# A change to a kernel

A Trainium2 kernel in Tile for eight cores. Each change is traced through the code before it is run; then its result is given, and at the end why.

## The inputs

From the reference program:

~~~python
kernel_name = 'mk_adj_ffn_d1_adj_r2_41131b'
~~~

The reference program's inputs, by name, type and shape, before any split over the cores:

~~~text
x: bfloat16 [1354, 256]
adj: bfloat16 [1354, 1354]
L0_gnn_W_sa: bfloat16 [256, 256]
L0_gnn_a_sa: bfloat16 [1, 512]
L0_gnn_W_gcnb: bfloat16 [256, 256]
L0_gnn_b_gcnb: bfloat16 [256]
L0_gnn_Wa: bfloat16 [1, 512]
L0_gnn_ba: bfloat16 [1]
L0_gnn_Wb: bfloat16 [1, 512]
L0_gnn_bb: bfloat16 [1]
L0_ffn_gate_w: bfloat16 [256, 16]
L0_ffn_routing_bias: bfloat16 [16]
L0_ffn_w1: bfloat16 [16, 256, 1365]
L0_ffn_w2: bfloat16 [16, 256, 1365]
L0_ffn_w3: bfloat16 [16, 1365, 256]
L0_ffn_sw1: bfloat16 [256, 1365]
L0_ffn_sw2: bfloat16 [256, 1365]
L0_ffn_sw3: bfloat16 [1365, 256]
~~~

## The kernel

This version passes the check below. Parts that the changes do not touch are left out, as marked.

~~~python
import concourse.bass as bass
from concourse import mybir
from concourse.masks import make_identity
BF = mybir.dt.bfloat16
F32 = mybir.dt.float32
ALU = mybir.AluOpType
ACT = mybir.ActivationFunctionType
AX = mybir.AxisListType
N, D, H, E = 1354, 256, 1365, 16
NT, LAST = 11, 74
OWN, HALF = 170, 85
HT = [128] * 10 + [85]
S, HS, NP, BIG, DUM = 216, 108, 5, 16384.0, 1360
TAB = DUM + S
FL = 340
PL = 256 + 16 + 4
U32, I32 = mybir.dt.uint32, mybir.dt.int32
ET = mybir.EngineType
def input_shard_spec():
    return {}
def kernel(tc, ins, outs):
    nc = tc.nc
    out = outs[0]
    x, adj = ins["x"], ins["adj"]
    with tc.sbuf_pool(name="const", bufs=1) as cp, \
         tc.sbuf_pool(name="work", bufs=2) as wp, \
         tc.sbuf_pool(name="wts", bufs=1) as wt:
        xa = cp.tile([128, NT, D], BF, name="xa")
# ... lines 29 to 33 left out
        xo = cp.tile([HALF, 2, D], BF, name="xo")
        nc.scalar.dma_start(out=xo[:], in_=x[bass.ds(start, OWN), :].rearrange("(h p) d -> p h d", p=HALF))
        ao = cp.tile([HALF, 2, N], BF, name="ao")
        nc.scalar.dma_start(out=ao[:], in_=adj[bass.ds(start, OWN), :].rearrange("(h p) d -> p h d", p=HALF))
        wsa = cp.tile([128, 2, D], BF, name="wsa")
        nc.scalar.dma_start(out=wsa[:], in_=ins["L0_gnn_W_sa"].rearrange("(k p) d -> p k d", p=128))
        prow = cp.tile([12, 128], BF, name="prow")
        for i, nm in enumerate(("L0_gnn_a_sa", "L0_gnn_Wa", "L0_gnn_Wb")):
            nc.sync.dma_start(out=prow[4 * i:4 * i + 4, :], in_=ins[nm].rearrange("o (k p) -> (o k) p", p=128))
        wgc = cp.tile([128, 2, D], BF, name="wgc")
        nc.sync.dma_start(out=wgc[:], in_=ins["L0_gnn_W_gcnb"].rearrange("(k p) d -> p k d", p=128))
        bgc = cp.tile([HALF, D], BF, name="bgc")
        nc.sync.dma_start(out=bgc[:], in_=ins["L0_gnn_b_gcnb"].rearrange("(o d) -> o d", o=1).to_broadcast([HALF, D]))
        bab = cp.tile([HALF, 2], BF, name="bab")
        nc.sync.dma_start(out=bab[:, 0:1], in_=ins["L0_gnn_ba"].rearrange("(o d) -> o d", o=1).to_broadcast([HALF, 1]))
        nc.sync.dma_start(out=bab[:, 1:2], in_=ins["L0_gnn_bb"].rearrange("(o d) -> o d", o=1).to_broadcast([HALF, 1]))
        gw = cp.tile([128, 2, E], BF, name="gw")
        nc.sync.dma_start(out=gw[:], in_=ins["L0_ffn_gate_w"].rearrange("(k p) e -> p k e", p=128))
        rb = cp.tile([HALF, E], BF, name="rb")
        nc.sync.dma_start(out=rb[:], in_=ins["L0_ffn_routing_bias"].rearrange("(o d) -> o d", o=1).to_broadcast([HALF, E]))
        ident = cp.tile([128, 128], BF, name="ident")
        make_identity(nc, ident[:])
        ident32 = cp.tile([128, 128], F32, name="ident32")
        nc.vector.tensor_copy(out=ident32[:], in_=ident[:])
        mhalf = cp.tile([128, 13], F32, name="mhalf")
        nc.vector.memset(mhalf[:], -0.5)
        ones = cp.tile([128, 128], BF, name="ones")
        nc.vector.memset(ones[:], 1.0)
        st = cp.tile([128, 13, 6], F32, name="st")
        nc.vector.memset(st[:], 1.0)
        W = []
        for j in range(3):
            W.append((wt.tile([128, 2, H], BF, name=f"w1_{j}"), wt.tile([128, 2, H], BF, name=f"w2_{j}"), wt.tile([128, 11, D], BF, name=f"w3_{j}")))
        W += W[0:3]
        def load_expert(j, e, behind=None):
# ... lines 69 to 77 left out
            if behind is not None:
                for d, b in zip(ds[:3], [behind] + ds):
                    tc.add_manual_dep(d.ins, b.ins.name, mybir.DependencyInfo(mybir.DependencyClass.Sync, mybir.DependencyReason.DATA), reason="rows first")
# ... lines 81 to 83 left out
        ohs = cp.tile([128, NP, E], F32, name="ohs")
        offs = cp.tile([128, NP], F32, name="offs")
        gio = cp.tile([128, 8, 3], F32, name="gio")
        nc.gpsimd.iota(gio[:], pattern=[[1, 8], [8, 3]], base=0, channel_multiplier=0, allow_small_or_imprecise_dtypes=True)
        g3 = cp.tile([128, 3], F32, name="g3")
        nc.vector.tensor_copy(out=g3[:], in_=gio[:, bass.ds(pid, 1), :].rearrange("p o j -> p (o j)"))
        eio = cp.tile([128, E], F32, name="eio")
        nc.gpsimd.iota(eio[:], pattern=[[1, E]], base=0, channel_multiplier=0, allow_small_or_imprecise_dtypes=True)
        eoh = cp.tile([128, 2, E], F32, name="eoh")
        nc.gpsimd.iota(eoh[:], pattern=[[-1, 2], [1, E]], base=0, channel_multiplier=0, allow_small_or_imprecise_dtypes=True)
        c2 = cp.tile([128, 1], F32, name="c2")
# ... lines 95 to 97 left out
        iof = cp.tile([128, S], F32, name="iof")
        nc.gpsimd.iota(iof[:], pattern=[[1, S]], base=0, channel_multiplier=0, allow_small_or_imprecise_dtypes=True)
        iob = cp.tile([128, S], BF, name="iob")
        nc.vector.tensor_copy(out=iob[:], in_=iof[:])
        one16 = cp.tile([128, E], F32, name="one16")
        nc.vector.memset(one16[:], 1.0)
        ndum = cp.tile([HS, 2], F32, name="ndum")
        nc.gpsimd.iota(ndum[:], pattern=[[-HS, 2]], base=-DUM, channel_multiplier=-1, allow_small_or_imprecise_dtypes=True)
        onesm = cp.tile([HALF, 128], BF, name="onesm")
        nc.vector.memset(onesm[:], 1.0)
        um = cp.tile([HALF, 128], BF, name="um")
        nc.vector.memset(um[:], 1.0)
        nc.gpsimd.affine_select(out=um[:], in_=um[:], pattern=[[1, 128]], compare_op=ALU.is_gt, fill=0.0, base=0, channel_multiplier=-1)
        valid = cp.tile([HALF, 16], BF, name="valid")
# ... lines 112 to 114 left out
        mine = cp.tile([HALF, 2, PL], BF, name="mine")
        auf = cp.tile([HALF, 2, 2], F32, name="auf")
# ... lines 117 to 121 left out
        M = cp.tile([HALF, 17, E], BF, name="M")
        nc.vector.memset(M[:, 16, :], 0.0)
        tab = nc.dram_tensor("tab", [TAB, PL], BF)
        acc = nc.dram_tensor("acc", [TAB, D], BF)
        zero = cp.tile([HALF, 4, PL], BF, name="zero")
# ... lines 127 to 130 left out
        nc.sync.dma_start(out=tab[DUM:TAB, :].rearrange("(p k) d -> p k d", k=3), in_=zero[:72, 0:3, :])
        gp = tc.psum_pool(name="gp", bufs=1)
        with gp as gp:
            rows = [128] * 10 + [LAST]
            rr = cp.tile([128, 13], F32, name="rr")
            nbs = cp.tile([128, 13], F32, name="nbs")
            def norm_consts(st, rr, nbs, lo, hi, p=128):
                n = hi - lo
                dd = wp.tile([128, 13], F32, tag="ln_d")
                sm = wp.tile([128, 13], F32, tag="ln_s")
                vv = wp.tile([128, 13], F32, tag="ln_v")
                nc.vector.tensor_tensor(out=dd[:p, :n], in0=st[:p, lo:hi, 1], in1=st[:p, lo:hi, 4], op=ALU.subtract)
                nc.vector.tensor_tensor(out=vv[:p, :n], in0=st[:p, lo:hi, 2], in1=st[:p, lo:hi, 5], op=ALU.add)
                nc.vector.scalar_tensor_tensor(out=dd[:p, :n], in0=dd[:p, :n], scalar=64.0, in1=dd[:p, :n], op0=ALU.mult, op1=ALU.mult)
                nc.vector.tensor_tensor(out=vv[:p, :n], in0=vv[:p, :n], in1=dd[:p, :n], op=ALU.add)
                nc.vector.tensor_scalar(out=vv[:p, :n], in0=vv[:p, :n], scalar1=1.0 / D, scalar2=1e-5, op0=ALU.mult, op1=ALU.add)
                nc.gpsimd.tensor_tensor(out=rr[:p, lo:hi], in0=vv[:p, :n], in1=mhalf[:p, :n], op=ALU.pow)
                nc.vector.tensor_tensor(out=sm[:p, :n], in0=st[:p, lo:hi, 1], in1=st[:p, lo:hi, 4], op=ALU.add)
                nc.vector.scalar_tensor_tensor(out=nbs[:p, lo:hi], in0=sm[:p, :n], scalar=-0.5, in1=rr[:p, lo:hi], op0=ALU.mult, op1=ALU.mult)
            def normalize(eng, out, src, k, r, rr=rr, nbs=nbs):
                if eng is nc.scalar:
                    nc.scalar.activation(out=out, in_=src, func=ACT.Identity, scale=rr[:r, k:k + 1], bias=nbs[:r, k:k + 1])
                else:
                    eng.tensor_scalar(out=out, in0=src, scalar1=rr[:r, k:k + 1], scalar2=nbs[:r, k:k + 1], op0=ALU.mult, op1=ALU.add)
            xn = cp.tile([128, NT, D], BF, name="xn")
            xno = cp.tile([HALF, 2, D], BF, name="xno")
            for k in range(3):
                nc.vector.bn_stats(out=st[:, 2 + k, :], in_=xa[:, k, :])
            for h in range(2):
                nc.vector.bn_stats(out=st[:HALF, h, :], in_=xo[:, h, :])
            for k in range(3, 6):
                nc.vector.bn_stats(out=st[:, 2 + k, :], in_=xa[:, k, :])
            norm_consts(st, rr, nbs, 0, 8)
            for k in range(6, NT):
                nc.vector.bn_stats(out=st[:rows[k], 2 + k, :], in_=xa[:rows[k], k, :])
            for h in range(2):
                normalize(nc.vector, xno[:, h, :], xo[:, h, :], h, HALF)
            norm_consts(st, rr, nbs, 8, 13)
            pv = gp.tile([128, 512], F32, name="pv")
            nc.vector.memset(pv[:, 0:32], 0.0)
            pvb = gp.tile([128, 12], BF, tag="tr", bufs=3)
            nc.tensor.transpose(pvb[:], prow[:], ident[:12, :12])
            cols = cp.tile([128, 3, 2, 2], BF, name="cols")
            nc.vector.tensor_copy(out=cols[:].rearrange("p a b c -> p (a b c)"), in_=pvb[:])
            pw = gp.tile([128, 2, D], BF, tag="tr", bufs=3)
# ... lines 176 to 178 left out
            wT = cp.tile([128, 2, D], BF, name="wT")
            nc.scalar.copy(out=wT[:], in_=pw[:])
            for k in range(2):
                for q in range(2):
                    nc.tensor.matmul(pv[:, 2 * k:2 * k + 2], lhsT=wT[:, q, k * 128:(k + 1) * 128], rhs=cols[:, 0, :, q], start=(q == 0), stop=(q == 1))
            vb = cp.tile([128, 2, 2], BF, name="vb")
            nc.vector.tensor_copy(out=vb[:].rearrange("p k s -> p (k s)"), in_=pv[:, 0:4])
            vlb = cp.tile([128, 2, 128], BF, name="vlb")
            nc.vector.tensor_copy(out=vlb[:], in_=vb[:, :, 0:1].to_broadcast([128, 2, 128]))
            xT0 = cp.tile([128, 2 * NT, 128], BF, name="xT0")
            for g in range(3):
                pt = gp.tile([128, 8, 128], BF, tag="tr", bufs=3)
                n = 8 if g < 2 else 6
                for i in range(n):
                    k, q = divmod(8 * g + i, 2)
# ... lines 194 to 196 left out
                if g == 2:
                    nc.scalar.copy(out=xT0[:, 20:22, :LAST], in_=pt[:, 4:6, :LAST])
            aT = cp.tile([128, NT, OWN], BF, name="aT")
            for ks in (range(0, 5), range(5, 10), range(10, 11)):
                pt = gp.tile([128, 5, 2, 86], BF, tag="tr", bufs=3)
                n, r = len(ks), rows[ks[0]]
                for k in ks:
                    for h in range(2):
                        nc.tensor.transpose(pt[:r, k - ks[0], h, :HALF], ao[:, h, k * 128:k * 128 + r], ident[:HALF, :HALF])
                ev = nc.vector.tensor_copy if ks[0] == 5 else nc.scalar.copy
                ev(out=aT[:r, ks[0]:ks[0] + n, :].rearrange("p k (h i) -> p k h i", h=2), in_=pt[:r, :n, :, :HALF])
            xoT = cp.tile([128, 2, OWN], BF, name="xoT")
            pt = gp.tile([128, 2, 2, 86], BF, tag="tr", bufs=3)
            for k in range(2):
                for h in range(2):
                    nc.tensor.transpose(pt[:, k, h, :HALF], xno[:, h, k * 128:(k + 1) * 128], ident[:HALF, :HALF])
            nc.vector.tensor_copy(out=xoT[:].rearrange("p k (h i) -> p k h i", h=2), in_=pt[:, :, :, :HALF])
            psl = gp.tile([128, OWN], F32, name="psl")
            for k in range(2):
                nc.tensor.matmul(psl[:], lhsT=vlb[:, k, :], rhs=xoT[:, k, :], start=(k == 0), stop=(k == 1))
            for k in range(2):
                nc.tensor.matmul(pv[:, 4:5], lhsT=ones[:], rhs=vb[:, k, 1:2], start=(k == 0), stop=(k == 1))
            vs = cp.tile([128, 1], F32, name="vs")
            nc.vector.tensor_copy(out=vs[:], in_=pv[:, 4:5])
            sr = cp.tile([128, NT], F32, name="sr")
            psr = pv[:, 16:32]
            for lo, hi in ((0, 6), (6, NT)):
                for k in range(lo, hi):
                    for q in range(2):
                        nc.tensor.matmul(psr[:rows[k], k:k + 1], lhsT=xT0[:, 2 * k + q, :rows[k]], rhs=vb[:, q, 1:2], start=(q == 0), stop=(q == 1))
                nc.vector.tensor_tensor(out=sr[:, lo:hi], in0=psr[:, lo:hi], in1=rr[:, 2 + lo:2 + hi], op=ALU.mult)
                nc.vector.scalar_tensor_tensor(out=sr[:, lo:hi], in0=nbs[:, 2 + lo:2 + hi], scalar=vs[:], in1=sr[:, lo:hi], op0=ALU.mult, op1=ALU.add)
            for k in range(NT):
                normalize(nc.scalar if k in (0, 2, 4) else nc.vector, xn[:rows[k], k, :], xa[:rows[k], k, :], 2 + k, rows[k])
            sc = cp.tile([128, NT, OWN], F32, name="sc")
            ex = cp.tile([128, NT, OWN], BF, name="ex")
            eT = cp.tile([128, NT, OWN], BF, name="eT")
            for lo, hi in ((0, 3), (3, 6), (6, 9), (9, 10), (10, 11)):
                r = rows[lo]
                for k in range(lo, hi):
                    nc.scalar.activation(out=sc[:r, k, :], in_=psl[:r], func=ACT.Identity, bias=sr[:r, k:k + 1])
                nc.vector.scalar_tensor_tensor(out=sc[:r, lo:hi, :], in0=sc[:r, lo:hi, :], scalar=0.01, in1=sc[:r, lo:hi, :], op0=ALU.mult, op1=ALU.max)
                nc.scalar.activation(out=ex[:r, lo:hi, :], in_=sc[:r, lo:hi, :], func=ACT.Exp, scale=-1.0)
                nc.vector.scalar_tensor_tensor(out=eT[:r, lo:hi, :], in0=aT[:r, lo:hi, :], scalar=0.0, in1=ex[:r, lo:hi, :], op0=ALU.not_equal, op1=ALU.mult)
            gT = cp.tile([128, 2, OWN], BF, name="gT")
            hT0 = cp.tile([128, 2, OWN], BF, name="hT0")
            for mat, dst, nm in ((aT, gT, "pag"), (eT, hT0, "peg")):
                pg2 = gp.tile([128, 2, OWN], F32, name=nm)
                for q in range(2):
                    for k in range(NT):
                        nc.tensor.matmul(pg2[:, q, :], lhsT=xn[:rows[k], k, q * 128:(q + 1) * 128], rhs=mat[:rows[k], k, :], start=(k == 0), stop=(k == NT - 1))
                nc.scalar.copy(out=dst[:], in_=pg2[:])
            pm = gp.tile([HALF, 64], F32, name="pm")
            for h in range(2):
                hs = slice(h * HALF, (h + 1) * HALF)
                for k in range(4):
                    nc.tensor.matmul(pm[:, 2 * h:2 * h + 2], lhsT=(gT[:, k, hs] if k < 2 else xoT[:, k - 2, hs]), rhs=cols[:, 1:3].rearrange("p a b c -> p a (b c)")[:, :, k], start=(k == 0), stop=(k == 3))
            for h in range(2):
                for k in range(NT):
                    nc.tensor.matmul(pm[:, 8 + h:9 + h], lhsT=eT[:rows[k], k, h * HALF:(h + 1) * HALF], rhs=ones[:rows[k], 0:1], start=(k == 0), stop=(k == NT - 1))
            pb = gp.tile([HALF, 2, D], F32, tag="tr", bufs=3)
            for h in range(2):
                for k in range(2):
                    nc.tensor.matmul(pb[:, h, :], lhsT=gT[:, k, h * HALF:(h + 1) * HALF], rhs=wgc[:, k, :], start=(k == 0), stop=(k == 1))
            pa = gp.tile([HALF, 2, D], F32, tag="tr", bufs=3)
            for h in range(2):
                for k in range(2):
                    nc.tensor.matmul(pa[:, h, :], lhsT=hT0[:, k, h * HALF:(h + 1) * HALF], rhs=wsa[:, k, :], start=(k == 0), stop=(k == 1))
            g = cp.tile([HALF, 2, 2], F32, name="g")
            nc.vector.tensor_tensor(out=g[:], in0=pm[:, 0:4].rearrange("p (h c) -> p h c", c=2), in1=bab[:].unsqueeze(1).to_broadcast([HALF, 2, 2]), op=ALU.add)
            nc.scalar.activation(out=g[:], in_=g[:], func=ACT.Tanh, scale=0.5)
            nc.vector.tensor_scalar(out=g[:], in0=g[:], scalar1=0.5, scalar2=0.5, op0=ALU.mult, op1=ALU.add)
            den = cp.tile([HALF, 2], F32, name="den")
            nc.vector.tensor_scalar(out=den[:], in0=pm[:, 8:10], scalar1=1e-5, scalar2=None, op0=ALU.add)
            nc.vector.reciprocal(out=den[:], in_=den[:])
            nc.vector.tensor_tensor(out=den[:], in0=den[:], in1=g[:, :, 0], op=ALU.mult)
            x5 = cp.tile([HALF, 2, D], F32, name="x5")
            nc.vector.tensor_scalar(out=x5[:], in0=xo[:], scalar1=0.5, scalar2=None, op0=ALU.add)
            zb = cp.tile([HALF, 2, D], F32, name="zb")
            nc.vector.tensor_tensor(out=zb[:], in0=pb[:], in1=bgc[:].unsqueeze(1).to_broadcast([HALF, 2, D]), op=ALU.add)
            y = cp.tile([HALF, 2, D], F32, name="y")
            xn2 = cp.tile([HALF, 2, D], F32, name="xn2")
            w = cp.tile([HALF, 2, E], F32, name="w")
            st2 = cp.tile([HALF, 2, 6], F32, name="st2")
            rr2 = cp.tile([HALF, 2], F32, name="rr2")
            nbs2 = cp.tile([HALF, 2], F32, name="nbs2")
            for h in range(2):
                nc.scalar.activation(out=zb[:, h, :], in_=zb[:, h, :], func=ACT.Identity, scale=g[:, h, 1:2])
            for h in range(2):
                nc.vector.scalar_tensor_tensor(out=zb[:, h, :], in0=pa[:, h, :], scalar=den[:, h:h + 1], in1=zb[:, h, :], op0=ALU.mult, op1=ALU.add)
                nc.scalar.activation(out=zb[:, h, :], in_=zb[:, h, :], func=ACT.Tanh, scale=0.5)
                nc.vector.scalar_tensor_tensor(out=y[:, h, :], in0=zb[:, h, :], scalar=0.5, in1=x5[:, h, :], op0=ALU.mult, op1=ALU.add)
                nc.vector.bn_stats(out=st2[:, h, :], in_=y[:, h, :])
            norm_consts(st2, rr2, nbs2, 0, 2, HALF)
            normalize(nc.vector, xn2[:, 0, :], y[:, 0, :], 0, HALF, rr2, nbs2)
            normalize(nc.scalar, xn2[:, 1, :], y[:, 1, :], 1, HALF, rr2, nbs2)
            xT = cp.tile([128, 2, OWN], BF, name="xT")
            xT32 = cp.tile([128, 2, OWN], F32, name="xT32")
            pt = gp.tile([128, 2, OWN], F32, tag="tr", bufs=3)
            for h in range(2):
                for k in range(2):
                    nc.tensor.transpose(pt[:, k, h * HALF:(h + 1) * HALF], xn2[:, h, k * 128:(k + 1) * 128], ident32[:HALF, :HALF])
            nc.vector.tensor_copy(out=xT32[:], in_=pt[:])
            nc.scalar.copy(out=xT[:], in_=pt[:])
            gw32 = cp.tile([128, 2, E], F32, name="gw32")
            nc.gpsimd.tensor_copy(out=gw32[:], in_=gw[:])
            for h in range(2):
                for k in range(2):
                    nc.tensor.matmul(pm[:, 16 + E * h:16 + E * (h + 1)], lhsT=xT32[:, k, h * HALF:(h + 1) * HALF], rhs=gw32[:, k, :], start=(k == 0), stop=(k == 1))
            lg = cp.tile([HALF, 2, E], F32, name="lg")
            nc.vector.tensor_tensor(out=lg[:], in0=pm[:, 16:48].rearrange("p (h e) -> p h e", e=E), in1=rb[:].unsqueeze(1).to_broadcast([HALF, 2, E]), op=ALU.add)
            m8 = cp.tile([HALF, 2, 8], F32, name="m8")
            for h in range(2):
                nc.vector.max(out=m8[:, h, :], in_=lg[:, h, :])
            exg = cp.tile([HALF, 2, E], F32, name="exg")
            nc.vector.tensor_tensor(out=exg[:], in0=lg[:], in1=m8[:, :, 0:1].to_broadcast([HALF, 2, E]), op=ALU.subtract)
            last_exp = nc.scalar.activation(out=exg[:], in_=exg[:], func=ACT.Exp)
            nc.vector.tensor_tensor(out=lg[:], in0=lg[:], in1=m8[:, :, 3:4].to_broadcast([HALF, 2, E]), op=ALU.is_ge)
            nc.vector.tensor_tensor(out=exg[:], in0=exg[:], in1=lg[:], op=ALU.mult)
            sm = cp.tile([HALF, 2], F32, name="sm")
            nc.vector.reduce_sum(out=sm[:], in_=exg[:], axis=AX.X)
            nc.vector.reciprocal(out=sm[:], in_=sm[:])
            nc.gpsimd.tensor_copy(out=mine[:, :, 0:D], in_=xn2[:])
            nc.vector.tensor_tensor(out=mine[:, :, D:D + E], in0=exg[:], in1=sm[:].unsqueeze(2).to_broadcast([HALF, 2, E]), op=ALU.mult)
        pp = tc.psum_pool(name="ps", bufs=2)
        man = tc.manual_schedule(engines={ET.PE, ET.DVE, ET.Activation, ET.Pool})
        with pp as pp, man:
            every = cp.tile([HALF, 8, 2, PL], BF, name="every")
# ... lines 325 to 329 left out
            nc.sync.dma_start(out=tab[0:DUM, :].rearrange("(s p) d -> p s d", p=HALF), in_=ev)
            def steps(gen, n=100):
                for _ in range(n):
                    if next(gen, True):
                        break
            def ffn_a(j, xt, n, fill=iter(()), per=0, hooks={}):
                w1, w2, w3 = W[j]
                hT = wp.tile([128, 11, S], BF, tag="hT")
                for t0 in range(0, 11, 2):
                    ts = list(range(t0, min(t0 + 2, 11)))
                    m, nt = HT[t0], len(ts)
                    pa = pp.tile([128, 2, S], F32, tag="a")
                    pb = pp.tile([128, 2, S], F32, tag="b")
# ... lines 343 to 346 left out
                    sg = wp.tile([128, 2, S], F32, tag="sg", bufs=2)
# ... lines 348 to 352 left out
            def ffn_b(j, hT, n, h):
                w3 = W[j][2]
                r = n // 2
                po = pp.tile([128, D], F32, tag="o")
                for t in range(11):
                    m = HT[t]
                    nc.tensor.matmul(po[:r], lhsT=hT[:m, t, h * r:(h + 1) * r], rhs=w3[:m, t, :], start=(t == 0), stop=(t == 10))
                return po
            yb = cp.tile([HALF, 2, D], BF, name="yb")
            hTs = ffn_a(0, xT, OWN)
            nc.vector.scalar_tensor_tensor(out=M[:, 0:16, :], in0=ev[:, :, D:D + E], scalar=0.0, in1=valid[:].unsqueeze(2).to_broadcast([HALF, 16, E]), op0=ALU.is_gt, op1=ALU.mult)
            prk = pp.tile([128, 17, E], F32, tag="tr")
# ... lines 365 to 367 left out
            Z = cp.tile([HALF, 16, E], F32, name="Z")
            nc.vector.scalar_tensor_tensor(out=Z[:], in0=prk[:HALF, 0:16, :], scalar=-BIG, in1=M[:, 0:16, :], op0=ALU.add, op1=ALU.mult)
            tot = cp.tile([128, E], F32, name="tot")
            nc.scalar.copy(out=tot[:], in_=prk[:, 16, :])
            eji = cp.tile([128, 3], I32, name="eji")
            def blocks():
                nb = cp.tile([128, E], F32, name="nb")
# ... lines 375 to 380 left out
                incl = cp.tile([128, E], F32, name="incl")
                nc.vector.tensor_tensor_scan(out=incl[:], data0=one16[:], data1=nb[:], initial=0.0, op0=ALU.mult, op1=ALU.add)
                yield
                excl = cp.tile([128, E], F32, name="excl")
# ... lines 385 to 387 left out
                lo = cp.tile([128, 3, E], F32, name="lo")
# ... lines 389 to 395 left out
                ej = cp.tile([128, 3], F32, name="ej")
# ... lines 397 to 402 left out
                b0 = cp.tile([128, 3], F32, name="b0")
# ... lines 404 to 412 left out
            def pick(j, eng):
                zs = wp.tile([HALF, 16, E], F32, tag="zs")
                eng.tensor_tensor(out=zs[:], in0=Z[:], in1=ohs[:HALF, j:j + 1, :].to_broadcast([HALF, 16, E]), op=ALU.mult)
                return zs
            def rows(j, zs):
                q = wp.tile([HALF, 16], F32, tag="q")
                nc.vector.reduce_sum(out=q[:], in_=zs[:], axis=AX.X)
                yield
                nc.vector.tensor_scalar(out=q[:], in0=q[:], scalar1=offs[:HALF, j:j + 1], scalar2=None, op0=ALU.add)
                pos[j]["q"] = q
                yield
            def index(j, pr, c, fetch):
                rs = wp.tile([HS, 2, c + 3], F32, tag="rs%d" % c)
                nc.vector.tensor_copy(out=rs[:], in_=pr[:])
                rid = wp.tile([HS, 2], F32, tag="rid")
                nc.vector.scalar_tensor_tensor(out=rid[:], in0=rs[:, :, c], scalar=float(HALF), in1=rs[:, :, c + 1], op0=ALU.mult, op1=ALU.add)
                dm = wp.tile([HS, 2], F32, tag="dm")
                nc.vector.scalar_tensor_tensor(out=dm[:], in0=rs[:, :, c + 2], scalar=-1.0, in1=ndum[:], op0=ALU.add, op1=ALU.mult)
                ri = wp.tile([HS, 2], I32, tag="ri", bufs=3)
                nc.vector.tensor_tensor(out=ri[:], in0=rid[:], in1=dm[:], op=ALU.add)
                pos[j].update(ri=ri, rs=rs)
                if fetch:
                    xg = wp.tile([HS, 2, PL], BF, tag="xg", bufs=3)
# ... lines 436 to 438 left out
            def onehot(j, zs, pool):
# ... lines 440 to 443 left out
                hh = wp.tile([HALF, 16, 2], F32, tag="hh")
                nc.vector.tensor_scalar(out=hh[:, :, 1], in0=q[:], scalar1=float(HS), scalar2=None, op0=ALU.is_ge)
                yield
                qi = wp.tile([HALF, 16], F32, tag="qi")
                nc.vector.scalar_tensor_tensor(out=qi[:], in0=hh[:, :, 1], scalar=-float(HS), in1=q[:], op0=ALU.mult, op1=ALU.add)
                A = wp.tile([HALF, 16, HS], BF, tag="A")
# ... lines 450 to 454 left out
                rb = wp.tile([HALF, 16, 2, 3], BF, tag="rb")
# ... lines 456 to 461 left out
            def locate(j):
                A, rb = pos[j]["A"], pos[j]["rb"]
                pr = pp.tile([HS, 2, 3], F32, tag="tr")
                for n, s in enumerate(pos[j]["order"]):
                    nc.tensor.matmul(pr[:].rearrange("p h c -> p (h c)"), lhsT=A[:, s, :], rhs=rb[:, s].rearrange("p h c -> p (h c)"), start=(n == 0), stop=(n == 15))
                index(j, pr, 0, True)
            def weights(j):
                w16 = pos[j]["xg"][:, :, D:D + E] if j else pos[j]["rs"][:, :, 0:E]
                wv = wp.tile([HS, 2, E], F32, tag="wv")
                nc.vector.tensor_tensor(out=wv[:], in0=w16, in1=ohs[:HS, j:j + 1, :].to_broadcast([HS, 2, E]), op=ALU.mult)
                ws = wp.tile([HS, 2], F32, tag="ws", bufs=3)
                nc.vector.reduce_sum(out=ws[:], in_=wv[:], axis=AX.X)
                pos[j].update(ws=ws, ys=wp.tile([HS, 2, D], BF, tag="ys", name="ys"))
            def flip(j):
                xg = pos[j]["xg"]
                xt = wp.tile([128, 2, S], BF, tag="xtg")
                pt = pp.tile([128, 2, S], BF, tag="tr")
                for h in range(2):
                    for k in range(2):
                        nc.tensor.transpose(pt[:, k, h * HS:(h + 1) * HS], xg[:, h, k * 128:(k + 1) * 128], ident[:HS, :HS])
                nc.scalar.copy(out=xt[:], in_=pt[:])
                return xt
            def put(j, h, po):
                ys, ri = pos[j]["ys"], pos[j]["ri"]
                nc.scalar.activation(out=ys[:, h, :], in_=po[:HS], func=ACT.Copy, scale=pos[j]["ws"][:, h:h + 1])
                d = nc.gpsimd.indirect_dma_start(out=acc[:, :], out_offset=bass.IndirectOffsetOnAxis(ap=ri[:, h:h + 1].bitcast(U32), axis=0), in_=ys[:, h, :], in_offset=None, compute_op=ALU.add)
                pos[j]["d%d" % h] = d
                if h:
                    tc.declare_no_dep(d.ins, pos[j]["d0"].ins, reason="disjoint rows")
# ... lines 491 to 495 left out
            P = wp.tile([HALF, 16, S], BF, tag="P", bufs=1)
# ... lines 497 to 499 left out
            px = [pp.tile([128, S], F32, tag="tr", name="px") for _ in range(2)]
# ... lines 501 to 507 left out
            xt = wp.tile([128, 2, S], BF, tag="xtg")
            nc.vector.tensor_copy(out=xt[:, 0, :], in_=px[0][:])
            nc.scalar.copy(out=xt[:, 1, :], in_=px[1][:])
            pos_s.append(ffn_b(0, hTs, OWN, 1))
            def load_dynamic(j):
                e = nc.values_load(eji[0:1, j - 2:j - 1], engines=[ET.SP], min_val=0, max_val=E - 1)
                load_expert(j + 1, e, pos[j - 1]["g"])
            def own():
                for h in range(2):
                    nc.vector.tensor_tensor(out=yb[:, h, :], in0=pos_s[h][:HALF], in1=y[:, h, :], op=ALU.add)
                nc.sync.dma_start(out=acc[bass.ds(pid * OWN, OWN), :].rearrange("(h p) d -> p h d", p=HALF), in_=yb[:])
            def first():
                steps(f1)
                locate(1)
            def zero_rows():
                pr = pp.tile([HS, 2, E + 3], F32, tag="tr")
                for h in range(2):
                    for s in range(16):
                        nc.tensor.matmul(pr[:, h, :], lhsT=P[:, s, h * HS:(h + 1) * HS], rhs=ev[:, s, D:D + E + 3], start=(s == 0), stop=(s == 15))
                index(0, pr, E, False)
# ... lines 528 to 554 left out
            gat = cp.tile([128, 8, FL], BF, name="gat")
            shard = cp.tile([128, FL], BF, name="shard")
# ... lines 557 to 568 left out
~~~

## The check

Each version is built for the chip and then run in the instruction-level simulator with its race detector on. The run must end, and the outputs must be finite and agree with the reference within bounds. A version can fail by a data race, a semaphore race, a deadlock, NaN or inf, wrong values, a read of memory that it has not written, or a refusal by the build. The simulator fills memory that was never written with NaN and refuses most reads of bytes that still belong to an earlier tile. Tile gives a tile its slot at its first write; tiles of one tag take their slots in the order in which the code first writes them, while other ready work may be reordered; a deadlock over slots is found when the kernel is built. The race detector takes semaphore waits and drains, with what follows from them, as order. Queue order serves between TensorE's matmuls and transposes, except in the row-tile case below; on another engine it does not order a compute instruction's write after an earlier compute instruction's read, whatever the distance. It also counts as data races, when nothing orders them, two engines on one PSUM bank and 32-partition quadrant, reads included; two matmuls from different row tiles of one tiling mode into one bank and quadrant; and two Pool instructions in which different Q7 cores both read or both write the same 16 partitions, the cores being counted from each operand's start partition. A wait on an engine's compute instruction covers its earlier compute instructions. Most reads of SBUF or PSUM bytes last written under another tensor's name are refused, padding included.

## Change 1, to the kernel above

~~~diff
--- before.py
+++ after.py
@@ -59,6 +59,8 @@
         nc.vector.memset(mhalf[:], -0.5)
         ones = cp.tile([128, 128], BF, name="ones")
         nc.vector.memset(ones[:], 1.0)
+        wz = cp.tile([128, 512], BF, name="wz")
+        nc.vector.memset(wz[:], 0.0)
         st = cp.tile([128, 13, 6], F32, name="st")
         nc.vector.memset(st[:], 1.0)
         W = []
@@ -130,14 +132,18 @@
         nc.sync.dma_start(out=acc[DUM:TAB, :].rearrange("(p k) d -> p k d", k=3), in_=zero[:72, 0:3, 0:D])
         nc.sync.dma_start(out=tab[DUM:TAB, :].rearrange("(p k) d -> p k d", k=3), in_=zero[:72, 0:3, :])
         gp = tc.psum_pool(name="gp", bufs=1)
-        with gp as gp:
+        man0 = tc.manual_schedule(engines={ET.PE, ET.DVE, ET.Activation, ET.Pool})
+        with gp as gp, man0:
             rows = [128] * 10 + [LAST]
+            idle = gp.tile([128, 512], F32, name="idle")
+            def warm(n):
+                for _ in range(n):
+                    nc.tensor.matmul(idle[:], lhsT=ones[:], rhs=wz[:], start=True, stop=True)
             rr = cp.tile([128, 13], F32, name="rr")
             nbs = cp.tile([128, 13], F32, name="nbs")
-            def norm_consts(st, rr, nbs, lo, hi, p=128):
+            def norm_a(st, rr, lo, hi, p=128):
                 n = hi - lo
                 dd = wp.tile([128, 13], F32, tag="ln_d")
-                sm = wp.tile([128, 13], F32, tag="ln_s")
                 vv = wp.tile([128, 13], F32, tag="ln_v")
                 nc.vector.tensor_tensor(out=dd[:p, :n], in0=st[:p, lo:hi, 1], in1=st[:p, lo:hi, 4], op=ALU.subtract)
                 nc.vector.tensor_tensor(out=vv[:p, :n], in0=st[:p, lo:hi, 2], in1=st[:p, lo:hi, 5], op=ALU.add)
@@ -145,6 +151,9 @@
                 nc.vector.tensor_tensor(out=vv[:p, :n], in0=vv[:p, :n], in1=dd[:p, :n], op=ALU.add)
                 nc.vector.tensor_scalar(out=vv[:p, :n], in0=vv[:p, :n], scalar1=1.0 / D, scalar2=1e-5, op0=ALU.mult, op1=ALU.add)
                 nc.gpsimd.tensor_tensor(out=rr[:p, lo:hi], in0=vv[:p, :n], in1=mhalf[:p, :n], op=ALU.pow)
+            def norm_b(st, rr, nbs, lo, hi, p=128):
+                n = hi - lo
+                sm = wp.tile([128, 13], F32, tag="ln_s")
                 nc.vector.tensor_tensor(out=sm[:p, :n], in0=st[:p, lo:hi, 1], in1=st[:p, lo:hi, 4], op=ALU.add)
                 nc.vector.scalar_tensor_tensor(out=nbs[:p, lo:hi], in0=sm[:p, :n], scalar=-0.5, in1=rr[:p, lo:hi], op0=ALU.mult, op1=ALU.mult)
             def normalize(eng, out, src, k, r, rr=rr, nbs=nbs):
@@ -154,39 +163,29 @@
                     eng.tensor_scalar(out=out, in0=src, scalar1=rr[:r, k:k + 1], scalar2=nbs[:r, k:k + 1], op0=ALU.mult, op1=ALU.add)
             xn = cp.tile([128, NT, D], BF, name="xn")
             xno = cp.tile([HALF, 2, D], BF, name="xno")
+            pv = gp.tile([128, 512], F32, name="pv")
+            nc.vector.memset(pv[:, 0:32], 0.0)
+            psr = pv[:, 16:32]
+            pm = pv[:HALF, 64:128]
+            warm(8)
             for k in range(3):
                 nc.vector.bn_stats(out=st[:, 2 + k, :], in_=xa[:, k, :])
-            for h in range(2):
-                nc.vector.bn_stats(out=st[:HALF, h, :], in_=xo[:, h, :])
-            for k in range(3, 6):
-                nc.vector.bn_stats(out=st[:, 2 + k, :], in_=xa[:, k, :])
-            norm_consts(st, rr, nbs, 0, 8)
-            for k in range(6, NT):
-                nc.vector.bn_stats(out=st[:rows[k], 2 + k, :], in_=xa[:rows[k], k, :])
-            for h in range(2):
-                normalize(nc.vector, xno[:, h, :], xo[:, h, :], h, HALF)
-            norm_consts(st, rr, nbs, 8, 13)
-            pv = gp.tile([128, 512], F32, name="pv")
-            nc.vector.memset(pv[:, 0:32], 0.0)
             pvb = gp.tile([128, 12], BF, tag="tr", bufs=3)
             nc.tensor.transpose(pvb[:], prow[:], ident[:12, :12])
-            cols = cp.tile([128, 3, 2, 2], BF, name="cols")
-            nc.vector.tensor_copy(out=cols[:].rearrange("p a b c -> p (a b c)"), in_=pvb[:])
             pw = gp.tile([128, 2, D], BF, tag="tr", bufs=3)
             for k in range(2):
                 for q in range(2):
                     nc.tensor.transpose(pw[:, q, k * 128:(k + 1) * 128], wsa[:, k, q * 128:(q + 1) * 128], ident[:])
             wT = cp.tile([128, 2, D], BF, name="wT")
             nc.scalar.copy(out=wT[:], in_=pw[:])
-            for k in range(2):
-                for q in range(2):
-                    nc.tensor.matmul(pv[:, 2 * k:2 * k + 2], lhsT=wT[:, q, k * 128:(k + 1) * 128], rhs=cols[:, 0, :, q], start=(q == 0), stop=(q == 1))
-            vb = cp.tile([128, 2, 2], BF, name="vb")
-            nc.vector.tensor_copy(out=vb[:].rearrange("p k s -> p (k s)"), in_=pv[:, 0:4])
-            vlb = cp.tile([128, 2, 128], BF, name="vlb")
-            nc.vector.tensor_copy(out=vlb[:], in_=vb[:, :, 0:1].to_broadcast([128, 2, 128]))
+            cols = cp.tile([128, 3, 2, 2], BF, name="cols")
+            nc.scalar.copy(out=cols[:].rearrange("p a b c -> p (a b c)"), in_=pvb[:])
+            for h in range(2):
+                nc.vector.bn_stats(out=st[:HALF, h, :], in_=xo[:, h, :])
+            for k in range(3, 6):
+                nc.vector.bn_stats(out=st[:, 2 + k, :], in_=xa[:, k, :])
             xT0 = cp.tile([128, 2 * NT, 128], BF, name="xT0")
-            for g in range(3):
+            def flip_x(g):
                 pt = gp.tile([128, 8, 128], BF, tag="tr", bufs=3)
                 n = 8 if g < 2 else 6
                 for i in range(n):
@@ -196,128 +195,193 @@
                 nc.scalar.copy(out=xT0[:, 8 * g:8 * g + nf, :], in_=pt[:, :nf, :])
                 if g == 2:
                     nc.scalar.copy(out=xT0[:, 20:22, :LAST], in_=pt[:, 4:6, :LAST])
+            flip_x(0)
+            norm_a(st, rr, 0, 8)
+            for k in range(2):
+                for q in range(2):
+                    nc.tensor.matmul(pv[:, 2 * k:2 * k + 2], lhsT=wT[:, q, k * 128:(k + 1) * 128], rhs=cols[:, 0, :, q], start=(q == 0), stop=(q == 1))
+            flip_x(1)
+            vb = cp.tile([128, 2, 2], BF, name="vb")
+            nc.vector.tensor_copy(out=vb[:].rearrange("p k s -> p (k s)"), in_=pv[:, 0:4])
+            vlb = cp.tile([128, 2, 128], BF, name="vlb")
+            nc.vector.tensor_copy(out=vlb[:], in_=vb[:, :, 0:1].to_broadcast([128, 2, 128]))
+            for k in range(2):
+                nc.tensor.matmul(pv[:, 4:5], lhsT=ones[:], rhs=vb[:, k, 1:2], start=(k == 0), stop=(k == 1))
+            vs = cp.tile([128, 1], F32, name="vs")
+            nc.vector.tensor_copy(out=vs[:], in_=pv[:, 4:5])
+            for k in range(6, NT):
+                nc.vector.bn_stats(out=st[:rows[k], 2 + k, :], in_=xa[:rows[k], k, :])
+            flip_x(2)
+            norm_b(st, rr, nbs, 0, 8)
+            norm_a(st, rr, 8, 13)
+            for h in range(2):
+                normalize(nc.vector, xno[:, h, :], xo[:, h, :], h, HALF)
             aT = cp.tile([128, NT, OWN], BF, name="aT")
-            for ks in (range(0, 5), range(5, 10), range(10, 11)):
+            def flip_a(ks, copy):
                 pt = gp.tile([128, 5, 2, 86], BF, tag="tr", bufs=3)
                 n, r = len(ks), rows[ks[0]]
                 for k in ks:
                     for h in range(2):
                         nc.tensor.transpose(pt[:r, k - ks[0], h, :HALF], ao[:, h, k * 128:k * 128 + r], ident[:HALF, :HALF])
-                ev = nc.vector.tensor_copy if ks[0] == 5 else nc.scalar.copy
-                ev(out=aT[:r, ks[0]:ks[0] + n, :].rearrange("p k (h i) -> p k h i", h=2), in_=pt[:r, :n, :, :HALF])
+                copy(out=aT[:r, ks[0]:ks[0] + n, :].rearrange("p k (h i) -> p k h i", h=2), in_=pt[:r, :n, :, :HALF])
+            sr = cp.tile([128, NT], F32, name="sr")
+            s99 = cp.tile([128, NT], F32, name="s99")
+            s01 = cp.tile([128, NT], F32, name="s01")
+            def s_right(lo, hi):
+                nc.vector.tensor_tensor(out=sr[:, lo:hi], in0=psr[:, lo:hi], in1=rr[:, 2 + lo:2 + hi], op=ALU.mult)
+                nc.vector.scalar_tensor_tensor(out=sr[:, lo:hi], in0=nbs[:, 2 + lo:2 + hi], scalar=vs[:], in1=sr[:, lo:hi], op0=ALU.mult, op1=ALU.add)
+                nc.vector.tensor_scalar(out=s99[:, lo:hi], in0=sr[:, lo:hi], scalar1=0.99, scalar2=None, op0=ALU.mult)
+                nc.vector.tensor_scalar(out=s01[:, lo:hi], in0=sr[:, lo:hi], scalar1=-0.01, scalar2=None, op0=ALU.mult)
+            def xv(lo, hi):
+                for k in range(lo, hi):
+                    for q in range(2):
+                        nc.tensor.matmul(psr[:rows[k], k:k + 1], lhsT=xT0[:, 2 * k + q, :rows[k]], rhs=vb[:, q, 1:2], start=(q == 0), stop=(q == 1))
+            flip_a(range(0, 5), nc.scalar.copy)
+            xv(0, 6)
             xoT = cp.tile([128, 2, OWN], BF, name="xoT")
             pt = gp.tile([128, 2, 2, 86], BF, tag="tr", bufs=3)
             for k in range(2):
                 for h in range(2):
                     nc.tensor.transpose(pt[:, k, h, :HALF], xno[:, h, k * 128:(k + 1) * 128], ident[:HALF, :HALF])
-            nc.vector.tensor_copy(out=xoT[:].rearrange("p k (h i) -> p k h i", h=2), in_=pt[:, :, :, :HALF])
+            nc.scalar.copy(out=xoT[:].rearrange("p k (h i) -> p k h i", h=2), in_=pt[:, :, :, :HALF])
             psl = gp.tile([128, OWN], F32, name="psl")
             for k in range(2):
                 nc.tensor.matmul(psl[:], lhsT=vlb[:, k, :], rhs=xoT[:, k, :], start=(k == 0), stop=(k == 1))
-            for k in range(2):
-                nc.tensor.matmul(pv[:, 4:5], lhsT=ones[:], rhs=vb[:, k, 1:2], start=(k == 0), stop=(k == 1))
-            vs = cp.tile([128, 1], F32, name="vs")
-            nc.vector.tensor_copy(out=vs[:], in_=pv[:, 4:5])
-            sr = cp.tile([128, NT], F32, name="sr")
-            psr = pv[:, 16:32]
-            for lo, hi in ((0, 6), (6, NT)):
-                for k in range(lo, hi):
-                    for q in range(2):
-                        nc.tensor.matmul(psr[:rows[k], k:k + 1], lhsT=xT0[:, 2 * k + q, :rows[k]], rhs=vb[:, q, 1:2], start=(q == 0), stop=(q == 1))
-                nc.vector.tensor_tensor(out=sr[:, lo:hi], in0=psr[:, lo:hi], in1=rr[:, 2 + lo:2 + hi], op=ALU.mult)
-                nc.vector.scalar_tensor_tensor(out=sr[:, lo:hi], in0=nbs[:, 2 + lo:2 + hi], scalar=vs[:], in1=sr[:, lo:hi], op0=ALU.mult, op1=ALU.add)
-            for k in range(NT):
-                normalize(nc.scalar if k in (0, 2, 4) else nc.vector, xn[:rows[k], k, :], xa[:rows[k], k, :], 2 + k, rows[k])
-            sc = cp.tile([128, NT, OWN], F32, name="sc")
+            l99 = cp.tile([128, OWN], F32, name="l99")
+            nc.scalar.activation(out=l99[:], in_=psl[:], func=ACT.Copy, scale=0.99)
+            s_right(0, 6)
+            flip_a(range(5, 10), nc.vector.tensor_copy)
+            xv(6, NT)
+            for h in range(2):
+                for k in range(2):
+                    nc.tensor.matmul(pm[:, 12 + h:13 + h], lhsT=xoT[:, k, h * HALF:(h + 1) * HALF], rhs=vb[:, k, 0:1], start=(k == 0), stop=(k == 1))
+            flip_a(range(10, 11), nc.scalar.copy)
+            un = cp.tile([128, NT, OWN], F32, name="un")
             ex = cp.tile([128, NT, OWN], BF, name="ex")
             eT = cp.tile([128, NT, OWN], BF, name="eT")
-            for lo, hi in ((0, 3), (3, 6), (6, 9), (9, 10), (10, 11)):
+            def relu_s(lo, hi):
+                for k in range(lo, hi):
+                    r = rows[k]
+                    nc.vector.tensor_scalar(out=un[:r, k, :], in0=l99[:r], scalar1=s99[:r, k:k + 1], scalar2=0.0, op0=ALU.add, op1=ALU.max)
+                    nc.scalar.activation(out=ex[:r, k, :], in_=un[:r, k, :], func=ACT.Exp, scale=-1.0, bias=s01[:r, k:k + 1])
+            def mask(lo, hi):
                 r = rows[lo]
+                nc.vector.scalar_tensor_tensor(out=eT[:r, lo:hi, :], in0=aT[:r, lo:hi, :], scalar=0.0, in1=ex[:r, lo:hi, :], op0=ALU.not_equal, op1=ALU.mult)
+            pag = gp.tile([128, 2, OWN], F32, name="pag")
+            peg = gp.tile([128, 2, OWN], F32, name="peg")
+            def agg(dst, mat, q, lo, hi):
                 for k in range(lo, hi):
-                    nc.scalar.activation(out=sc[:r, k, :], in_=psl[:r], func=ACT.Identity, bias=sr[:r, k:k + 1])
-                nc.vector.scalar_tensor_tensor(out=sc[:r, lo:hi, :], in0=sc[:r, lo:hi, :], scalar=0.01, in1=sc[:r, lo:hi, :], op0=ALU.mult, op1=ALU.max)
-                nc.scalar.activation(out=ex[:r, lo:hi, :], in_=sc[:r, lo:hi, :], func=ACT.Exp, scale=-1.0)
-                nc.vector.scalar_tensor_tensor(out=eT[:r, lo:hi, :], in0=aT[:r, lo:hi, :], scalar=0.0, in1=ex[:r, lo:hi, :], op0=ALU.not_equal, op1=ALU.mult)
+                    nc.tensor.matmul(dst[:, q, :], lhsT=xn[:rows[k], k, q * 128:(q + 1) * 128], rhs=mat[:rows[k], k, :], start=(k == 0), stop=(k == NT - 1))
+            relu_s(0, 3)
+            for k in range(0, 3):
+                normalize(nc.vector, xn[:, k, :], xa[:, k, :], 2 + k, 128)
+            relu_s(3, 6)
+            norm_b(st, rr, nbs, 8, 13)
+            for k in range(9, NT):
+                normalize(nc.gpsimd, xn[:rows[k], k, :], xa[:rows[k], k, :], 2 + k, rows[k])
+            s_right(6, NT)
+            mask(0, 3)
+            relu_s(6, NT)
+            for k in range(3, 6):
+                normalize(nc.vector, xn[:, k, :], xa[:, k, :], 2 + k, 128)
+            agg(pag, aT, 0, 0, 6)
+            mask(3, 6)
+            for k in range(6, 9):
+                normalize(nc.vector, xn[:, k, :], xa[:, k, :], 2 + k, 128)
+            agg(pag, aT, 0, 6, NT)
+            agg(pag, aT, 1, 0, NT)
             gT = cp.tile([128, 2, OWN], BF, name="gT")
+            nc.scalar.copy(out=gT[:], in_=pag[:])
+            mask(6, 10)
+            mask(10, 11)
+            agg(peg, eT, 0, 0, NT)
             hT0 = cp.tile([128, 2, OWN], BF, name="hT0")
-            for mat, dst, nm in ((aT, gT, "pag"), (eT, hT0, "peg")):
-                pg2 = gp.tile([128, 2, OWN], F32, name=nm)
-                for q in range(2):
-                    for k in range(NT):
-                        nc.tensor.matmul(pg2[:, q, :], lhsT=xn[:rows[k], k, q * 128:(q + 1) * 128], rhs=mat[:rows[k], k, :], start=(k == 0), stop=(k == NT - 1))
-                nc.scalar.copy(out=dst[:], in_=pg2[:])
-            pm = gp.tile([HALF, 64], F32, name="pm")
+            nc.scalar.copy(out=hT0[:, 0, :], in_=peg[:, 0, :])
+            agg(peg, eT, 1, 0, NT)
+            nc.vector.tensor_copy(out=hT0[:, 1, :], in_=peg[:, 1, :])
             for h in range(2):
                 hs = slice(h * HALF, (h + 1) * HALF)
                 for k in range(4):
                     nc.tensor.matmul(pm[:, 2 * h:2 * h + 2], lhsT=(gT[:, k, hs] if k < 2 else xoT[:, k - 2, hs]), rhs=cols[:, 1:3].rearrange("p a b c -> p a (b c)")[:, :, k], start=(k == 0), stop=(k == 3))
-            for h in range(2):
+            pb = gp.tile([HALF, 2, D], F32, tag="tr", bufs=3)
+            for h in range(2):
+                for k in range(2):
+                    nc.tensor.matmul(pb[:, h, :], lhsT=gT[:, k, h * HALF:(h + 1) * HALF], rhs=wgc[:, k, :], start=(k == 0), stop=(k == 1))
+            pa = [gp.tile([HALF, D], F32, tag="tr", bufs=3, name="pa") for _ in range(2)]
+            for h in range(2):
+                for k in range(2):
+                    nc.tensor.matmul(pa[h][:], lhsT=hT0[:, k, h * HALF:(h + 1) * HALF], rhs=wsa[:, k, :], start=(k == 0), stop=(k == 1))
                 for k in range(NT):
                     nc.tensor.matmul(pm[:, 8 + h:9 + h], lhsT=eT[:rows[k], k, h * HALF:(h + 1) * HALF], rhs=ones[:rows[k], 0:1], start=(k == 0), stop=(k == NT - 1))
-            pb = gp.tile([HALF, 2, D], F32, tag="tr", bufs=3)
-            for h in range(2):
-                for k in range(2):
-                    nc.tensor.matmul(pb[:, h, :], lhsT=gT[:, k, h * HALF:(h + 1) * HALF], rhs=wgc[:, k, :], start=(k == 0), stop=(k == 1))
-            pa = gp.tile([HALF, 2, D], F32, tag="tr", bufs=3)
-            for h in range(2):
-                for k in range(2):
-                    nc.tensor.matmul(pa[:, h, :], lhsT=hT0[:, k, h * HALF:(h + 1) * HALF], rhs=wsa[:, k, :], start=(k == 0), stop=(k == 1))
             g = cp.tile([HALF, 2, 2], F32, name="g")
+            den = cp.tile([HALF, 2], F32, name="den")
+            eps = cp.tile([HALF, 2], F32, name="eps")
+            nc.scalar.activation(out=eps[:], in_=pm[:, 12:14], func=ACT.Exp, scale=0.01)
             nc.vector.tensor_tensor(out=g[:], in0=pm[:, 0:4].rearrange("p (h c) -> p h c", c=2), in1=bab[:].unsqueeze(1).to_broadcast([HALF, 2, 2]), op=ALU.add)
             nc.scalar.activation(out=g[:], in_=g[:], func=ACT.Tanh, scale=0.5)
-            nc.vector.tensor_scalar(out=g[:], in0=g[:], scalar1=0.5, scalar2=0.5, op0=ALU.mult, op1=ALU.add)
-            den = cp.tile([HALF, 2], F32, name="den")
-            nc.vector.tensor_scalar(out=den[:], in0=pm[:, 8:10], scalar1=1e-5, scalar2=None, op0=ALU.add)
-            nc.vector.reciprocal(out=den[:], in_=den[:])
-            nc.vector.tensor_tensor(out=den[:], in0=den[:], in1=g[:, :, 0], op=ALU.mult)
-            x5 = cp.tile([HALF, 2, D], F32, name="x5")
-            nc.vector.tensor_scalar(out=x5[:], in0=xo[:], scalar1=0.5, scalar2=None, op0=ALU.add)
             zb = cp.tile([HALF, 2, D], F32, name="zb")
             nc.vector.tensor_tensor(out=zb[:], in0=pb[:], in1=bgc[:].unsqueeze(1).to_broadcast([HALF, 2, D]), op=ALU.add)
+            nc.vector.tensor_scalar(out=g[:], in0=g[:], scalar1=0.5, scalar2=0.5, op0=ALU.mult, op1=ALU.add)
+            x5 = cp.tile([HALF, 2, D], F32, name="x5")
             y = cp.tile([HALF, 2, D], F32, name="y")
-            xn2 = cp.tile([HALF, 2, D], F32, name="xn2")
-            w = cp.tile([HALF, 2, E], F32, name="w")
             st2 = cp.tile([HALF, 2, 6], F32, name="st2")
             rr2 = cp.tile([HALF, 2], F32, name="rr2")
             nbs2 = cp.tile([HALF, 2], F32, name="nbs2")
-            for h in range(2):
-                nc.scalar.activation(out=zb[:, h, :], in_=zb[:, h, :], func=ACT.Identity, scale=g[:, h, 1:2])
-            for h in range(2):
-                nc.vector.scalar_tensor_tensor(out=zb[:, h, :], in0=pa[:, h, :], scalar=den[:, h:h + 1], in1=zb[:, h, :], op0=ALU.mult, op1=ALU.add)
+            yT = cp.tile([128, 2, OWN], F32, name="yT")
+            for h in range(2):
+                nc.scalar.activation(out=zb[:, h, :], in_=zb[:, h, :], func=ACT.Copy, scale=g[:, h, 1:2])
+            nc.vector.tensor_scalar(out=x5[:], in0=xo[:], scalar1=0.5, scalar2=None, op0=ALU.add)
+            gw32 = cp.tile([128, 2, E], F32, name="gw32")
+            nc.gpsimd.tensor_copy(out=gw32[:], in_=gw[:])
+            for k in range(2):
+                nc.tensor.matmul(pm[:, 48:64], lhsT=ones[:, 0:HALF], rhs=gw[:, k, :], start=(k == 0), stop=(k == 1))
+            csb = cp.tile([HALF, E], F32, name="csb")
+            nc.vector.tensor_copy(out=csb[:], in_=pm[:, 48:64])
+            warm(3)
+            for h in range(2):
+                nc.vector.scalar_tensor_tensor(out=den[:, h:h + 1], in0=eps[:, h:h + 1], scalar=1e-5, in1=pm[:, 8 + h:9 + h], op0=ALU.mult, op1=ALU.add)
+                nc.vector.reciprocal(out=den[:, h:h + 1], in_=den[:, h:h + 1])
+                nc.vector.tensor_tensor(out=den[:, h:h + 1], in0=den[:, h:h + 1], in1=g[:, h, 0:1], op=ALU.mult)
+                nc.vector.scalar_tensor_tensor(out=zb[:, h, :], in0=pa[h][:], scalar=den[:, h:h + 1], in1=zb[:, h, :], op0=ALU.mult, op1=ALU.add)
                 nc.scalar.activation(out=zb[:, h, :], in_=zb[:, h, :], func=ACT.Tanh, scale=0.5)
+            for h in range(2):
+                hs = slice(h * HALF, (h + 1) * HALF)
                 nc.vector.scalar_tensor_tensor(out=y[:, h, :], in0=zb[:, h, :], scalar=0.5, in1=x5[:, h, :], op0=ALU.mult, op1=ALU.add)
                 nc.vector.bn_stats(out=st2[:, h, :], in_=y[:, h, :])
-            norm_consts(st2, rr2, nbs2, 0, 2, HALF)
-            normalize(nc.vector, xn2[:, 0, :], y[:, 0, :], 0, HALF, rr2, nbs2)
-            normalize(nc.scalar, xn2[:, 1, :], y[:, 1, :], 1, HALF, rr2, nbs2)
-            xT = cp.tile([128, 2, OWN], BF, name="xT")
-            xT32 = cp.tile([128, 2, OWN], F32, name="xT32")
-            pt = gp.tile([128, 2, OWN], F32, tag="tr", bufs=3)
-            for h in range(2):
+                pt = gp.tile([128, 2, HALF], F32, tag="tr", bufs=3)
                 for k in range(2):
-                    nc.tensor.transpose(pt[:, k, h * HALF:(h + 1) * HALF], xn2[:, h, k * 128:(k + 1) * 128], ident32[:HALF, :HALF])
-            nc.vector.tensor_copy(out=xT32[:], in_=pt[:])
-            nc.scalar.copy(out=xT[:], in_=pt[:])
-            gw32 = cp.tile([128, 2, E], F32, name="gw32")
-            nc.gpsimd.tensor_copy(out=gw32[:], in_=gw[:])
-            for h in range(2):
+                    nc.tensor.transpose(pt[:, k, :], y[:, h, k * 128:(k + 1) * 128], ident32[:HALF, :HALF])
+                nc.scalar.copy(out=yT[:, :, hs], in_=pt[:])
                 for k in range(2):
-                    nc.tensor.matmul(pm[:, 16 + E * h:16 + E * (h + 1)], lhsT=xT32[:, k, h * HALF:(h + 1) * HALF], rhs=gw32[:, k, :], start=(k == 0), stop=(k == 1))
+                    nc.tensor.matmul(pm[:, 16 + E * h:16 + E * (h + 1)], lhsT=yT[:, k, hs], rhs=gw32[:, k, :], start=(k == 0), stop=(k == 1))
+                warm(2)
+            norm_a(st2, rr2, 0, 2, HALF)
+            norm_b(st2, rr2, nbs2, 0, 2, HALF)
             lg = cp.tile([HALF, 2, E], F32, name="lg")
-            nc.vector.tensor_tensor(out=lg[:], in0=pm[:, 16:48].rearrange("p (h e) -> p h e", e=E), in1=rb[:].unsqueeze(1).to_broadcast([HALF, 2, E]), op=ALU.add)
+            exg = cp.tile([HALF, 2, E], F32, name="exg")
             m8 = cp.tile([HALF, 2, 8], F32, name="m8")
             for h in range(2):
+                nc.vector.scalar_tensor_tensor(out=lg[:, h, :], in0=csb[:], scalar=nbs2[:, h:h + 1], in1=rb[:], op0=ALU.mult, op1=ALU.add)
+            normalize(nc.scalar, mine[:, 0, 0:D], y[:, 0, :], 0, HALF, rr2, nbs2)
+            for h in range(2):
+                nc.vector.scalar_tensor_tensor(out=lg[:, h, :], in0=pm[:, 16 + E * h:16 + E * (h + 1)], scalar=rr2[:, h:h + 1], in1=lg[:, h, :], op0=ALU.mult, op1=ALU.add)
+            for h in range(2):
                 nc.vector.max(out=m8[:, h, :], in_=lg[:, h, :])
-            exg = cp.tile([HALF, 2, E], F32, name="exg")
             nc.vector.tensor_tensor(out=exg[:], in0=lg[:], in1=m8[:, :, 0:1].to_broadcast([HALF, 2, E]), op=ALU.subtract)
             last_exp = nc.scalar.activation(out=exg[:], in_=exg[:], func=ACT.Exp)
             nc.vector.tensor_tensor(out=lg[:], in0=lg[:], in1=m8[:, :, 3:4].to_broadcast([HALF, 2, E]), op=ALU.is_ge)
+            normalize(nc.vector, mine[:, 1, 0:D], y[:, 1, :], 1, HALF, rr2, nbs2)
             nc.vector.tensor_tensor(out=exg[:], in0=exg[:], in1=lg[:], op=ALU.mult)
             sm = cp.tile([HALF, 2], F32, name="sm")
             nc.vector.reduce_sum(out=sm[:], in_=exg[:], axis=AX.X)
             nc.vector.reciprocal(out=sm[:], in_=sm[:])
-            nc.gpsimd.tensor_copy(out=mine[:, :, 0:D], in_=xn2[:])
             nc.vector.tensor_tensor(out=mine[:, :, D:D + E], in0=exg[:], in1=sm[:].unsqueeze(2).to_broadcast([HALF, 2, E]), op=ALU.mult)
+            xT = cp.tile([128, 2, OWN], BF, name="xT")
+            pt = gp.tile([128, 2, 2, 86], BF, tag="tr", bufs=3)
+            for h in range(2):
+                for k in range(2):
+                    nc.tensor.transpose(pt[:, k, h, :HALF], mine[:, h, k * 128:(k + 1) * 128], ident[:HALF, :HALF])
+            nc.vector.tensor_copy(out=xT[:].rearrange("p k (h i) -> p k h i", h=2), in_=pt[:, :, :, :HALF])
         pp = tc.psum_pool(name="ps", bufs=2)
         man = tc.manual_schedule(engines={ET.PE, ET.DVE, ET.Activation, ET.Pool})
         with pp as pp, man:
~~~

### Trace

1. Hunks, in order.
 - `wz` [128, 512] BF is added and zeroed.
 - `man0 = tc.manual_schedule(...)` now wraps the `gp` block, `idle` takes a bank, and `warm(n)` issues matmuls into it.
 - `norm_consts` splits into `norm_a` (to `rr`) and `norm_b` (to `nbs`).
 - `pv` moves up, and `pm` becomes `pv[:HALF, 64:128]`. Statistics and transposes are reordered, and `cols` is copied by ScalarE.
 - `flip_x`, `flip_a`, `xv`, `s_right` are functions; `s99`, `s01`, `l99`, `un` replace `sc`.
 - `agg` splits the sums into `pag` and `peg`. `pa` becomes two tiles of tag "tr".
 - The router works from `y`, `yT`, `csb`, and `eps` enters the attention denominator `den`. `mine` is written by ScalarE and VectorE, and `xT` comes from `mine`.

2. Does the pool fit in PSUM? The banks are `idle` 1, `pv` 1, tag "tr" 3, `psl` 1 (170 × 4 = 680 B), `pag` 1 and `peg` 1 (1360 B each). That is 8 of 8, and the old `pm` bank has become `idle`. In SBUF `wz` 1024, `l99` 680, `yT` 1360 and small tiles come in, while `xn2` 2048, `xT32` 1360 and `w` go out. Growth is near zero.

3. Can fixed program order deadlock on the three "tr" slots? The first writes run `pvb`, `pw`, x0, x1, x2, a0, xoT, a1, a2, `pb`, `pa[0]`, `pa[1]`, y0, y1, xT.
 - First trips: x1 takes a slot that `pw` or `pvb` has left; `pw` is read by the `wT` copy and `pvb` by the `cols` copy, and both stand before `flip_x(1)` in the code.
 - Middle: a2 needs a0, which `flip_a(range(0, 5), nc.scalar.copy)` has copied.
 - Last: y0 needs `pb`, whose reader `in0=pb[:]` is earlier. y1 needs `pa[0]` and xT needs `pa[1]`, both read in the `den` loop before.
 Every release precedes the new first write in code order, and engines follow code order, so no cycle arises.

4. Does one engine wait for something later on another? ScalarE copies `gT` before the last masks. The `pag` sums need `xn` 0..8 from VectorE, all issued before `mask(6, 10)`, and 9 and 10 from Pool. VectorE's `mask(6, 10)` needs `ex`, issued on ScalarE before `gT`. The chain points backward only.

5. Do accumulation groups in the merged `pv` bank destroy each other? The Trainium skill's PSUM page says that `first_mm` clears written bits, not data, over the bank and quadrants. The question is therefore whether a group is open when another starts there. `pv[:, 2k:2k+2]` runs q = 0, 1 back to back. `psr` columns, `pm[:, 12 + h]`, `pm[:, 0:4]` with k = 0..3, `pm[:, 8 + h]` with k = 0..10, and columns 48:64 are each contiguous inside the bank. `pa[h]` goes to another bank. For `pag`, q = 0 runs 0..5, then 6..10, and only then does q = 1 start. `peg` follows the same order. No group is cut.

6. Are there unwritten PSUM reads? `s_right(6, NT)` reads `psr[:, 6:11]` on 128 partitions, but column 10 is written on 74. `nc.vector.memset(pv[:, 0:32], 0.0)` covers columns 16:32. `pm` reads 0:4, 8:10, 12:14, 16:48 and 48:64, each written on 85 partitions.

7. Can two engines hit one bank? ScalarE reads `pm[:, 12:14]` and VectorE reads `pm[:, 0:4]` with no data edge between them. Both are the same tensor `pv`, and Tile serializes a same-bank pair of two engines within a tensor. ScalarE's read of `peg[:, 0, :]` and PE's q = 1 writes fall under the same tracker. `idle` is touched by PE alone, from row 0 with K = 128.

8. Are statistics ready where used? `norm_a(st, rr, 0, 8)` follows the statistics of h = 0, 1 and k = 0..5, which are slots 0..7. `norm_b(..., 0, 8)` precedes `xno` and `s_right(0, 6)`, which use slots 2..7. `norm_a(..., 8, 13)` follows k = 6..10, and slot 12's rows past 74 hold the memset 1.0. `norm_b(..., 8, 13)` precedes `s_right(6, NT)`, the Pool normalizing of k = 9, 10 (slots 11, 12) and the later k = 6..8. `xn` is covered as 0..2, 3..5, 6..8, 9..10.

9. Are the Pool operations legal? `normalize(nc.gpsimd, ...)` has SBUF operands only and starts at partition 0, so each core keeps its own 16 partitions. Its read of Pool's `rr` is a tracked dependency.

10. Is the attention algebra right? With s = l + r, max(0.01s, s) = 0.01s + max(0.99s, 0). `un` = max(l99 + s99, 0), and `ex` = exp(-un - 0.01r). The missing factor exp(-0.01l) depends only on the output row, so it divides out of numerator and denominator except for the added 1e-5. That must become 1e-5·exp(0.01l). `eps` is exp(0.01·`pm[:, 12:14]`), and that column is `xoT` times `vb[:, k, 0:1]`, the same vector that `vlb` broadcasts into `psl`. `den` = eps·1e-5 + the row sum. It closes exactly.

11. Is the router algebra right? `lg` = rr2·(y·gw) + nbs2·csb + rb, where `csb` sums `gw` over d through `ones`. With xn2 = rr2·y + nbs2 this is the old logit. `yT` and `gw32` stay fp32, the column sum of bf16 weights accumulates in fp32, so only rounding in the last bits differs.

12. Does in-place work bite? `exg` reads `lg` before the `is_ge` overwrite, in the old order. `den[:, h]` is finished per h before `zb`. `stt` operands: `pa[h]` or `pm` is the only PSUM tensor in each instruction, as the skill's PSUM page requires.

13. Is `xT` sound? `mine[:, 0, 0:D]` is written by ScalarE and `mine[:, 1, 0:D]` by VectorE, both before the transposes. The bf16 runs are 85 long, an odd length, and the PSUM page pairs slots in 4-byte words. The row pitch is 86 elements = 172 B, so each run starts aligned, the extra half falls in the pad, and the copy reads `:HALF`. `xT` keeps its (h, i) order, as `ffn_a` expects from the old layout.

14. Do names survive? `rows` is later rebound to a function, but all closures that use it are called before. `nf` is set in an omitted part of `flip_x`. `ev` was a function before and must be rebound in omitted lines, since `tab` is written from it. No printed later line uses `xn2`, `sc` or `norm_consts`.

15. Forecast: no printed line gives a fault. The riskiest new access is `pm` sharing `pv`'s bank among PE, VectorE and ScalarE. It is closed by `pm = pv[:HALF, 64:128]`, one tensor for the tracker, with every group contiguous. A residual risk is the omitted lines and router ties. The version should pass.

Verdict before the run: it passes the check (chance of passing: 84 in 100).

### Result

The version passed the check.

## Why change 1 passed

A near version read memory that it had not written, or went out of bounds:

~~~text
concourse.bass_interp.WorkerFailure: Worker process crashed during simulation: 1 (exit code 1), 2 (exit code 1), 3 (exit code 1), 4 (exit code 1), 5 (exit code 1), 6 (exit code 1), 7 (exit code 1), 8 (exit code 1)
Worker 1 raised RuntimeError: Attempt to read data for sbuf tensor nbs_225 (id: 50) accessed memory that's uninitialized
(The other workers' errors are in this exception's `raised`, and on stderr.)
~~~

From that version to this one:

~~~diff
--- before.py
+++ after.py
@@ -257,6 +257,4 @@
                     nc.tensor.matmul(pm[:, 12 + h:13 + h], lhsT=xoT[:, k, h * HALF:(h + 1) * HALF], rhs=vb[:, k, 0:1], start=(k == 0), stop=(k == 1))
             flip_a(range(10, 11), nc.scalar.copy)
-            for k in range(9, NT):
-                normalize(nc.gpsimd, xn[:rows[k], k, :], xa[:rows[k], k, :], 2 + k, rows[k])
             un = cp.tile([128, NT, OWN], F32, name="un")
             ex = cp.tile([128, NT, OWN], BF, name="ex")
@@ -280,4 +278,6 @@
             relu_s(3, 6)
             norm_b(st, rr, nbs, 8, 13)
+            for k in range(9, NT):
+                normalize(nc.gpsimd, xn[:rows[k], k, :], xa[:rows[k], k, :], 2 + k, rows[k])
             s_right(6, NT)
             mask(0, 3)
~~~

The easiest place to break is the split of `norm_consts`. `norm_a(st, rr, 8, 13)` yields only `rr`, while `nbs` for slots 8..12 waits for `norm_b(st, rr, nbs, 8, 13)`, issued much later. The Pool calls for k = 9 and 10 read `nbs[:r, k:k + 1]` at slots 2 + 9 = 11 and 2 + 10 = 12. In the passing version they stand after that `norm_b`, so Tile sees a write to wait for.

The near version issued the same two calls right after `flip_a(range(10, 11), nc.scalar.copy)`. At that point only `norm_b(st, rr, nbs, 0, 8)` had been written, covering slots 0..7, so no earlier write existed to depend on. Its run stopped with uninitialized data in `nbs_225`, whose name fits `nbs`. The message gives no instruction or column, but the two moved calls are all that differs, and they read `nbs` only at slots 11 and 12. `rr` was already covered by `norm_a(st, rr, 8, 13)`, which agrees with `nbs` being the tensor named.

The rule comes from the code and the message: a dependency is tracked only on accesses issued earlier, and most reads before the first write, such as this one by a Pool compute instruction, are refused. The other new risks close too: the groups in `pv` are contiguous, and `eps` restores the factor dropped from `ex`. On a chip the near version was not run.

The trace in hindsight. The forecast was right. Step 8 decided it: it lists `norm_b(..., 8, 13)` before the Pool normalizing of k = 9, 10 and names slots 11 and 12, which is the order the near version lacked. One detail of step 8 is false: it gives slots 2..7 for `xno` and `s_right(0, 6)` together, but `xno` is normalized with slots 0 and 1; `norm_b(st, rr, nbs, 0, 8)` covers those too, so the conclusion stands. Step 15 ranked `pm` in `pv`'s bank as the riskiest access; the run says nothing against its closing line, but the near failure lay in step 8's order. The result settles the open doubts of step 14 on `nf` and the rebinding of `ev`, which rested on left-out lines, and the residual doubt of step 15 on omitted lines and router ties, for the simulator's inputs. Step 13's word on the layout that `ffn_a` expects also rested partly on left-out lines.

To carry over. When one helper that produced two results is split and its halves are moved apart, check for each reader, by slot, that both halves covering that slot are issued before it, readers moved to another engine included.
